# Up-weight residual split shared between Pool and Vector, and the last-chunk schedule rewritten

A Trainium2 kernel in raw Bass, reviewed for correctness before it was run.

## The reference

~~~python
import numpy as np
import jax
import jax.numpy as jnp
def _softmax(x, axis=-1):
    return jax.nn.softmax(x, axis=axis)
def _gelu(x):
    return jax.nn.gelu(x, approximate=True)
def _silu(x):
    return jax.nn.silu(x)
def _sigmoid(x):
    return jax.nn.sigmoid(x)
def _layernorm(x, axis=-1, eps=1e-05):
    m = jnp.mean(x, axis=axis, keepdims=True)
    v = jnp.var(x, axis=axis, keepdims=True)
    return (x - m) / jnp.sqrt(v + eps)
def _scatter_add(tgt, idx, src, axis=0):
    return tgt.at[idx].add(src)
def _segment_sum(src, seg, n):
    return jax.ops.segment_sum(src, seg, n)
kernel_name = 'mk_adaln_ffn_d1_seqx_r4_86e2f0'
def setup_inputs(seed: int=0):
    np.random.seed(seed)
    _w = jnp.asarray
    def _rec_inputs():
        import jax
        import jax.numpy as jnp
        _rk = jax.random.key(seed)
        x = -7.109e-05 + 0.9999 * jax.random.normal(jax.random.fold_in(_rk, 1), (8, 256, 1024), jnp.float32)
        _lenS = 256 - jax.random.randint(jax.random.fold_in(_rk, 7), (8,), 0, max(1, 256 // 4) + 1, jnp.int32)
        _lenS2 = 256 - jax.random.randint(jax.random.fold_in(_rk, 8), (8,), 0, max(1, 256 // 4) + 1, jnp.int32)
        itok_B_0_15 = jax.random.randint(jax.random.fold_in(_rk, 11), (8,), 0, 16, jnp.int32)
        return (x, itok_B_0_15)
    x, itok_B_0_15 = _rec_inputs()
    def _L0_cond_setup():
        import jax, jax.numpy as jnp
        import numpy as np
        MAX_LORAS = 16
        IN, OUT = (1024, 1024)
        B, S = (8, 512)
        key = jax.random.key(seed)
        k1, k2, k3 = jax.random.split(key, 3)
        x = jax.random.normal(k1, (B, S, IN), dtype=jnp.float32)
        adapter_ids = jax.random.randint(k2, (B,), 0, MAX_LORAS)
        weight = jax.random.normal(k3, (MAX_LORAS, OUT, IN), dtype=jnp.float32) * 0.02
        return {'x': x, 'adapter_ids': adapter_ids, 'weight': weight}
    _L0_cond_all = _L0_cond_setup()
    _L0_cond_in = {k: v for k, v in _L0_cond_all.items() if k in ('weight',)}
    del _L0_cond_all
    def _L0_ffn_setup():
        import jax, jax.numpy as jnp
        import numpy as np
        B, L, H, Dh, M = (4, 512, 16, 64, 256)
        D = H * Dh
        key = jax.random.key(seed)
        kx, ku, kd, kp = jax.random.split(key, 4)
        x = jax.random.normal(kx, (B, L, D), dtype=jnp.float32)
        up = jax.random.normal(ku, (H, Dh, M), dtype=jnp.float32)
        down = jax.random.normal(kd, (H, M, Dh), dtype=jnp.float32)
        perm = jax.random.permutation(kp, D)
        return {'x': x, 'up': up, 'down': down, 'perm': perm}
    _L0_ffn_all = _L0_ffn_setup()
    _L0_ffn_in = {k: v for k, v in _L0_ffn_all.items() if k in ('up', 'down', 'perm')}
    del _L0_ffn_all
    return {'x': x, 'itok_B_0_15': itok_B_0_15, 'L0_cond_weight': _L0_cond_in['weight'], 'L0_ffn_up': _L0_ffn_in['up'], 'L0_ffn_down': _L0_ffn_in['down'], 'L0_ffn_perm': _L0_ffn_in['perm']}
def reference(x, itok_B_0_15, L0_cond_weight, L0_ffn_up, L0_ffn_down, L0_ffn_perm):
    import jax
    import jax.numpy as jnp
    def _L0_cond_ref(x, adapter_ids, weight):
        import jax, jax.numpy as jnp
        import numpy as np
        MAX_LORAS = 16
        IN, OUT = (1024, 1024)
        B, S = (8, 512)
        w = weight[adapter_ids]
        return jnp.einsum('bsi,boi->bso', x, w)
    def _L0_ffn_ref(x, up, down, perm):
        import jax, jax.numpy as jnp
        import numpy as np
        B, L, H, Dh, M = (4, 512, 16, 64, 256)
        D = H * Dh
        b, l, Dm = x.shape
        h, d = (up.shape[0], up.shape[1])
        unperm = jnp.argsort(perm)
        t = x.reshape(b * l, Dm)
        t = t[:, perm]
        t = t.reshape(b * l, h, d)
        t = jnp.einsum('bhd,hdm->bhm', t, up)
        t = jax.nn.gelu(t, approximate=False)
        t = jnp.einsum('bhm,hmd->bhd', t, down)
        t = t.reshape(b * l, h * d)
        t = t[:, unperm]
        out = t.reshape(b, l, Dm)
        return out
    x = x + _L0_ffn_ref(_L0_cond_ref(x, itok_B_0_15, L0_cond_weight), L0_ffn_up, L0_ffn_down, L0_ffn_perm)
    return x
_drawn_inputs = setup_inputs
def setup_inputs(seed=0):
    import zlib
    import numpy as np
    out = dict(_drawn_inputs(seed))
    spreads = {}
    factors = {}
    for name, (base, spread) in spreads.items():
        noise = np.random.default_rng([zlib.crc32(name.encode()), seed]).standard_normal(out[name].shape)
        drawn = base * np.exp(spread * noise) if base else spread * noise
        out[name] = jnp.asarray(drawn.astype(out[name].dtype))
    for name, factor in factors.items():
        out[name] = (out[name] * factor).astype(out[name].dtype)
    return out
~~~

## The kernel before

This version failed with a data race:

~~~text
RaceCondition: Serialization hazard (Pool instruction with Q7 core 0 reading SBUF partitions 64-79 then Pool instruction with Q7 core 4 reading SBUF partitions 64-79): the earlier instruction is Pool instruction #17 and engine Pool is only synchronized with Pool instructions through #13 when the current instruction issues; two Q7 cores both reading, or both writing, the same 16 SBUF partitions at the same time can corrupt data and hang the Pool engine (seen on trn2 hardware). Make the Pool engine wait for the earlier instruction's completion before it issues the current one.
Earlier instruction:
I-329 :  PL TensorTensor wait:S[up_hi_done]>=4 out=[dt.float32r@up_lo_set+2048:[[4096, 64], [1, 2048]]] in=[dt.float32@hidden_set+262144:[[4096, 64], [1, 2048]], dt.float32@up_hi_set+264192:[[4096, 64], [1, 2048]]] op=AluOpType.subtract  update:S[up_lo_done]++1
Current instruction:
I-334 :  PL DMACopy out=[dt.float32@t_raw_set:[[2048, 128], [1, 512]]] in=[dt.float32@y_rows_set:[[512, 1024], [1, 512]], dt.int32@idx_set:[[32, 128], [1, 1]], R[Pool_last_index_332]] queue=qPoolDynamic mode=Copy oob_is_err=True cce_op=AluOpType.bypass single_packet=False ant_dge_precooked=False  update:S[t_in0]+=16
~~~

~~~python
from contextlib import ExitStack
import numpy as np
import concourse.bass as bass
from concourse import mybir
F32 = mybir.dt.float32
F32R = mybir.dt.float32r
I32 = mybir.dt.int32
ALU = mybir.AluOpType
ACT = mybir.ActivationFunctionType
P = 128
B, S, D = 8, 256, 1024
NW = 16
H, DH, M = 16, 64, 256
KT = D // P
OU = 256
OT = OU // P
LPB = D // OU
BC = 2
CH = B // BC
TOK = BC * S
LU = BC * LPB
FU = H // 2
MT = M // P
HALF = KT // 2
PIECES = 4
PK = KT // PIECES
WRAW, WS, XS = 4, 2, 2
TG, SS, HS, XR, YS = 4, 2, 2, 8, 2
LAG = 3
PROLOGUE = [("L", i) for i in range(LU)]
LEAD = 2
BODY = [("L", i) for i in range(LEAD)]
for _i in range(LEAD, LU):
    BODY += [("L", _i), ("F", _i - LEAD)]
BODY += [("F", i) for i in range(LU - LEAD, FU)]
UP_STEPS = (5, 6, 7, 7)
LAST_BODY = BODY[:2 * (LU - 1) - LEAD] + [("L", LU - 1)] + [("F", i) for i in range(LU - LEAD - 2, FU)]
EPILOGUE = [("F", i) for i in range(FU)]
def build(nc, x_cols, x_rows, w, up, down, perm, ids, out_rows):
    y_rows = nc.dram_tensor("y_rows", [CH * D, TOK], F32, kind="Internal").ap()
    ctx = ExitStack()
    with ctx:
        def sb(name, shape, dt):
            return ctx.enter_context(nc.sbuf_tensor(name, shape, dt))
        def pb(name, shape):
            return ctx.enter_context(nc.psum_tensor(name, shape, F32))
        def sem(name):
            return ctx.enter_context(nc.semaphore(name))
        idx = sb("idx", [P, CH, FU], I32)
        w_raw = sb("w_raw", [P, WRAW, KT, OU], F32)
        w_hi = sb("w_hi", [P, WS, KT, OU], F32R)
        w_lo = sb("w_lo", [P, WS, KT, OU], F32R)
        x_raw = sb("x_raw", [P, KT, S], F32)
        x_hi = sb("x_hi", [P, XS, KT, S], F32R)
        x_lo = sb("x_lo", [P, XS, KT, S], F32R)
        up_hi = sb("up_hi", [P, H, M], F32R)
        up_lo = sb("up_lo", [P, H, M], F32R)
        down_sb = sb("down_sb", [P, H, MT, DH], F32)
        y_out = sb("y_out", [P, YS, OT, S], F32)
        t_raw = sb("t_raw", [P, TG, TOK], F32)
        t_split = sb("t_split", [P, SS, 2, TOK], F32R)
        hidden = sb("hidden", [P, HS, 2, MT, TOK], F32)
        rows = sb("rows", [P, XR, TOK], F32)
        up_raw = hidden[:, 0, :, :, :].rearrange("p h m t -> p (h m t)").rearrange("p (h m) -> p h m", h=H // 2)
        ps_y = [pb(f"ps_y{i}", [P, OT, S]) for i in range(2)]
        ps_up = [pb(f"ps_up{i}", [P, MT, TOK]) for i in range(2)]
        ps_dn = [pb(f"ps_dn{i}", [P, TOK]) for i in range(2)]
        perm_in = sem("perm_in")
        w_in = [sem(f"w_in{i}") for i in range(WRAW)]
        x_in = sem("x_in")
        first_w_in = [sem(f"first_w_in{n}") for n in range(PIECES)]
        first_x_in = [sem(f"first_x_in{n}") for n in range(PIECES)]
        up_in = sem("up_in")
        down_in = sem("down_in")
        y_parked = [sem(f"y_parked{i}") for i in range(YS)]
        t_in = [sem(f"t_in{i}") for i in range(TG)]
        rows_in = [sem(f"rows_in{i}") for i in range(XR)]
        out_written = [sem(f"out_written{i}") for i in range(XR)]
        first_w_hi = sem("first_w_hi")
        first_w_lo = sem("first_w_lo")
        first_x_hi = sem("first_x_hi")
        first_x_lo = sem("first_x_lo")
        idx_ready = sem("idx_ready")
        w_hi_done = sem("w_hi_done")
        w_lo_done = sem("w_lo_done")
        x_hi_done = sem("x_hi_done")
        x_lo_done = sem("x_lo_done")
        up_hi_done = sem("up_hi_done")
        up_lo_done = sem("up_lo_done")
        lora_done = sem("lora_done")
        y_copied = sem("y_copied")
        t_hi_done = sem("t_hi_done")
        t_lo_done = sem("t_lo_done")
        up_done = sem("up_done")
        gelu_done = sem("gelu_done")
        down_done = sem("down_done")
        added = sem("added")
        block = ctx.enter_context(nc.Block())
        def over_chunks(eng, steps):
            steps(0, None, True)
            with eng.Fori(1, CH - 1) as c:
                steps(c, c - 1, True)
            steps(CH - 1, CH - 2, False)
            steps(None, CH - 1, False)
        def up_part(n):
            half = n // 2
            below, above = slice(0, DH), slice(DH, P)
            own = (below, above)[half]
            return slice(half * H // 2, (half + 1) * H // 2), own, own if n % 2 == 0 else (above, below)[half]
        def plan(lora, ffn):
            if lora is None or ffn is None:
                return PROLOGUE if ffn is None else EPILOGUE
            return LAST_BODY if isinstance(lora, int) else BODY
        @block.sync
        def _(sp):
            def adapter_of(b):
                return sp.value_load(ids[0:1, bass.ds(b, 1)], min_val=0, max_val=NW - 1)
            def load_x(b):
                if isinstance(b, int) and b == 1:
                    sp.wait_ge(first_x_lo, PIECES)
                else:
                    sp.wait_ge(x_lo_done, b - 1)
                sp.dma_start(x_raw[:, :, :], x_cols[bass.ds(b, 1), :, :, :].rearrange("a p k s -> (a p) k s")).then_inc(x_in, 16)
            def load_w(chunk, i, adapter):
                g = LU * chunk + i
                if isinstance(g, int) and g == WRAW:
                    sp.wait_ge(first_w_lo, PIECES)
                elif not isinstance(g, int) or g > WRAW:
                    sp.wait_ge(w_lo_done, 2 * (g - WRAW))
                sp.dma_start(w_raw[:, i % WRAW, :, :],
                             w[bass.ds(adapter * LPB + i % LPB, 1), :, :, :].rearrange("a p k o -> (a p) k o")
                             ).then_inc(w_in[i % WRAW], 16)
            adapter = adapter_of(0)
            for n in range(PIECES):
                k = slice(n * PK, (n + 1) * PK)
                sp.dma_start(w_raw[:, 0, k, :],
                             w[bass.ds(adapter * LPB, 1), :, k, :].rearrange("a p k o -> (a p) k o")).then_inc(first_w_in[n], 16)
            for i in range(1, LPB):
                load_w(0, i, adapter)
            load_x(1)
            adapter = adapter_of(1)
            for i in range(LPB, LU):
                if i == LU - 2:
                    sp.dma_start(up_raw[:, :, :], up).then_inc(up_in, 16)
                load_w(0, i, adapter)
            sp.dma_start(down_sb[:, :, :, :], down).then_inc(down_in, 16)
            with sp.Fori(1, CH) as chunk:
                for r in range(BC):
                    load_x(BC * chunk + r)
                    adapter = adapter_of(BC * chunk + r)
                    for i in range(LPB * r, LPB * (r + 1)):
                        load_w(chunk, i, adapter)
        @block.gpsimd
        def _(pool):
            pool.dma_start(idx[:, 0, :], perm).then_inc(perm_in, 16)
            for n in range(PIECES):
                k = slice(n * PK, (n + 1) * PK)
                pool.wait_ge(first_x_hi, n + 1)
                nc.gpsimd.tensor_tensor(x_lo[:, 0, k, :], x_raw[:, k, :], x_hi[:, 0, k, :].bitcast(F32),
                                        ALU.subtract).then_inc(first_x_lo, 1)
            pool.wait_ge(perm_in, 16)
            for chunk in range(1, CH):
                nc.gpsimd.tensor_scalar(idx[:, chunk, :], idx[:, 0, :], D * chunk, None, ALU.add).then_inc(idx_ready, 1)
            pool.wait_ge(idx_ready, CH - 1)
            for n in range(len(UP_STEPS)):
                pool.wait_ge(up_hi_done, n + 1)
                heads, of, to = up_part(n)
                nc.gpsimd.tensor_tensor(up_lo[to, heads, :], up_raw[of, :, :], up_hi[of, heads, :].bitcast(F32),
                                        ALU.subtract).then_inc(up_lo_done, 1)
            def rows_of(f):
                return bass.IndirectOffsetOnAxis(ap=idx[:, f // FU, f % FU:f % FU + 1], axis=0)
            def scatter(f):
                pool.wait_ge(added, f + 1)
                nc.gpsimd.indirect_dma_start(out_rows, rows_of(f), rows[:, f % XR, :], None).then_inc(out_written[f % XR], 16)
            for f in range(CH * FU):
                chunk = f // FU
                if f % FU == 0:
                    for s in range(YS):
                        pool.wait_ge(y_parked[s], 16 * (LU // YS) * (chunk + 1))
                if f >= TG:
                    pool.wait_ge(t_lo_done, f - TG + 1)
                nc.gpsimd.indirect_dma_start(t_raw[:, f % TG, :], None, y_rows[0:D * (chunk + 1), :],
                                             rows_of(f)).then_inc(t_in[f % TG], 16)
                if f >= XR:
                    pool.wait_ge(out_written[f % XR], 16 * (f // XR))
                nc.gpsimd.indirect_dma_start(rows[:, f % XR, :], None, x_rows, rows_of(f)).then_inc(rows_in[f % XR], 16)
                if f >= LAG:
                    scatter(f - LAG)
            for f in range(CH * FU - LAG, CH * FU):
                scatter(f)
            for s in range(XR):
                pool.wait_ge(out_written[s], 16 * CH)
        @block.scalar
        def _(act):
            def w_high(chunk, i):
                g = LU * chunk + i
                act.wait_ge(w_in[i % WRAW], 16 * ((LU // WRAW) * chunk + i // WRAW + (i % WRAW > 0)))
                if not isinstance(g, int) or g >= WS:
                    act.wait_ge(lora_done, g - WS + 1)
                for n in range(2):
                    k = slice(n * HALF, (n + 1) * HALF)
                    nc.scalar.activation(w_hi[:, i % WS, k, :], w_raw[:, i % WRAW, k, :], ACT.Copy).then_inc(w_hi_done, 1)
            def x_high(b, slot):
                act.wait_ge(x_in, 16 * b)
                if not isinstance(b, int) or b >= XS:
                    act.wait_ge(lora_done, LPB * (b - XS + 1))
                nc.scalar.activation(x_hi[:, slot, :, :], x_raw[:, :, :], ACT.Copy).then_inc(x_hi_done, 1)
            def y_away(chunk, i):
                g = LU * chunk + i
                row, tok = (i % LPB) * OU, (i // LPB) * S
                act.wait_ge(lora_done, g + 1)
                if not isinstance(g, int) or g >= YS:
                    act.wait_ge(y_parked[i % YS], 16 * ((LU // YS) * chunk + i // YS))
                if isinstance(g, int) and g == 0:
                    nc.scalar.activation(y_out[:, 0, 0, :], ps_y[0][:, 0, :], ACT.Copy)
                    nc.scalar.activation(y_out[:, 0, 1, :], ps_dn[0][:, 0:S], ACT.Copy).then_inc(y_copied, 1)
                else:
                    nc.scalar.activation(y_out[:, i % YS, :, :], ps_y[i % 2][:, :, :], ACT.Copy).then_inc(y_copied, 1)
                act.wait_ge(y_copied, g + 1)
                act.dma_start(y_rows[bass.ds(D * chunk + row, OU), tok:tok + S].rearrange("(o p) s -> p o s", o=OT),
                              y_out[:, i % YS, :, :]).then_inc(y_parked[i % YS], 16)
            def t_high(chunk, i):
                act.wait_ge(t_in[i % TG], 16 * ((FU // TG) * chunk + i // TG + 1))
                if i >= SS:
                    act.wait_ge(up_done, 2 * (FU * chunk + i - SS + 1))
                nc.scalar.activation(t_split[0:DH, i % SS, 0, :], t_raw[0:DH, i % TG, :], ACT.Copy).then_inc(t_hi_done, 1)
                nc.scalar.activation(t_split[DH:P, i % SS, 1, :], t_raw[DH:P, i % TG, :], ACT.Copy).then_inc(t_hi_done, 1)
            def gelu(chunk, i):
                if i >= HS:
                    act.wait_ge(down_done, FU * chunk + i - HS + 1)
                elif isinstance(chunk, int):
                    act.wait_ge(down_done, FU * chunk)
                for h in range(2):
                    act.wait_ge(up_done, 2 * (FU * chunk + i) + h + 1)
                    nc.scalar.activation(hidden[:, i % HS, h, :, :], ps_up[h][:, :, :], ACT.Gelu).then_inc(gelu_done, 1)
            for n in range(PIECES):
                k = slice(n * PK, (n + 1) * PK)
                act.dma_start(x_raw[:, k, :], x_cols[0:1, :, k, :].rearrange("a p k s -> (a p) k s")).then_inc(first_x_in[n], 16)
            for n in range(PIECES):
                k = slice(n * PK, (n + 1) * PK)
                act.wait_ge(first_x_in[n], 16)
                nc.scalar.activation(x_hi[:, 0, k, :], x_raw[:, k, :], ACT.Copy).then_inc(first_x_hi, 1)
                act.wait_ge(first_w_in[n], 16)
                nc.scalar.activation(w_hi[:, 0, k, :], w_raw[:, 0, k, :], ACT.Copy).then_inc(first_w_hi, 1)
            def steps(lora, ffn, more):
                if lora is None:
                    t_high(ffn, 0)
                for kind, i in plan(lora, ffn):
                    if kind == "L":
                        if i + 1 < LU:
                            w_high(lora, i + 1)
                        elif more:
                            w_high(lora + 1, 0)
                        if i == 2:
                            x_high(BC * lora + 1, 1)
                        if i == 2 + LPB and more:
                            x_high(BC * lora + 2, 0)
                        if ffn is not None and i == LEAD:
                            t_high(ffn, 0)
                        y_away(lora, i)
                        for n in [n for n, step in enumerate(UP_STEPS) if ffn is None and step == i]:
                            act.wait_ge(up_in, 16)
                            heads, of, to = up_part(n)
                            nc.scalar.activation(up_hi[to, heads, :], up_raw[of, :, :], ACT.Copy).then_inc(up_hi_done, 1)
                    else:
                        if i + 1 < FU:
                            t_high(ffn, i + 1)
                        if not isinstance(ffn, int):
                            act.wait_ge(up_lo_done, len(UP_STEPS))
                        gelu(ffn, i)
            over_chunks(act, steps)
        @block.vector
        def _(dve):
            def w_low(chunk, i):
                g = LU * chunk + i
                for n in range(2):
                    k = slice(n * HALF, (n + 1) * HALF)
                    dve.wait_ge(w_hi_done, 2 * (g - 1) + n + 1)
                    nc.vector.tensor_tensor(w_lo[:, i % WS, k, :], w_raw[:, i % WRAW, k, :],
                                            w_hi[:, i % WS, k, :].bitcast(F32), ALU.subtract).then_inc(w_lo_done, 1)
            def x_low(b, slot):
                dve.wait_ge(x_hi_done, b)
                nc.vector.tensor_tensor(x_lo[:, slot, :, :], x_raw[:, :, :], x_hi[:, slot, :, :].bitcast(F32),
                                        ALU.subtract).then_inc(x_lo_done, 1)
            def t_low(chunk, i):
                f = FU * chunk + i
                dve.wait_ge(t_hi_done, 2 * (f + 1))
                nc.vector.tensor_tensor(t_split[DH:P, i % SS, 0, :], t_raw[0:DH, i % TG, :],
                                        t_split[0:DH, i % SS, 0, :].bitcast(F32), ALU.subtract)
                nc.vector.tensor_tensor(t_split[0:DH, i % SS, 1, :], t_raw[DH:P, i % TG, :],
                                        t_split[DH:P, i % SS, 1, :].bitcast(F32), ALU.subtract).then_inc(t_lo_done, 1)
            def add_x(chunk, i):
                f = FU * chunk + i
                dve.wait_ge(rows_in[i], 16 * (chunk + 1))
                dve.wait_ge(down_done, f + 1)
                nc.vector.tensor_tensor(rows[:, i, :], ps_dn[i % 2][:, :], rows[:, i, :], ALU.add).then_inc(added, 1)
            for n in range(PIECES):
                k = slice(n * PK, (n + 1) * PK)
                dve.wait_ge(first_w_hi, n + 1)
                nc.vector.tensor_tensor(w_lo[:, 0, k, :], w_raw[:, 0, k, :], w_hi[:, 0, k, :].bitcast(F32),
                                        ALU.subtract).then_inc(first_w_lo, 1)
            def steps(lora, ffn, more):
                if lora is None:
                    t_low(ffn, 0)
                for kind, i in plan(lora, ffn):
                    if kind == "L":
                        if i + 1 < LU:
                            w_low(lora, i + 1)
                        elif more:
                            w_low(lora + 1, 0)
                        if i == 2:
                            x_low(BC * lora + 1, 1)
                        if i == 2 + LPB and more:
                            x_low(BC * lora + 2, 0)
                        if ffn is not None and i == LEAD:
                            t_low(ffn, 0)
                    else:
                        if i + 1 < FU:
                            t_low(ffn, i + 1)
                        if i > 0:
                            add_x(ffn, i - 1)
                if ffn is not None:
                    add_x(ffn, FU - 1)
            over_chunks(dve, steps)
        @block.tensor
        def _(pe):
            def first_lora_unit():
                for n in range(PIECES):
                    pe.wait_ge(first_x_lo, n + 1)
                    pe.wait_ge(first_w_lo, n + 1)
                    for o, acc in enumerate((ps_y[0][:, 0, :], ps_dn[0][:, 0:S])):
                        col = slice(o * P, (o + 1) * P)
                        for k in range(n * PK, (n + 1) * PK):
                            nc.tensor.matmul(acc, w_hi[:, 0, k, col], x_hi[:, 0, k, :], start=(k == 0), stop=False)
                            nc.tensor.matmul(acc, w_hi[:, 0, k, col], x_lo[:, 0, k, :], start=False, stop=False)
                            last = nc.tensor.matmul(acc, w_lo[:, 0, k, col], x_hi[:, 0, k, :], start=False, stop=(k == KT - 1))
                last.then_inc(lora_done, 1)
            def lora_unit(chunk, i):
                g = LU * chunk + i
                xs, ws = i // LPB, i % WS
                if i % LPB == 0:
                    pe.wait_ge(x_lo_done, BC * chunk + xs)
                if not isinstance(g, int) or g >= 2:
                    pe.wait_ge(y_copied, g - 1)
                for o in range(OT):
                    col = slice(o * P, (o + 1) * P)
                    for k in range(KT):
                        if o == 0 and k % HALF == 0:
                            pe.wait_ge(w_lo_done, 2 * (g - 1) + k // HALF + 1)
                        acc = ps_y[i % 2][:, o, :]
                        nc.tensor.matmul(acc, w_hi[:, ws, k, col], x_hi[:, xs, k, :], start=(k == 0), stop=False)
                        nc.tensor.matmul(acc, w_hi[:, ws, k, col], x_lo[:, xs, k, :], start=False, stop=False)
                        last = nc.tensor.matmul(acc, w_lo[:, ws, k, col], x_hi[:, xs, k, :], start=False, stop=(k == KT - 1))
                last.then_inc(lora_done, 1)
            def up_unit(chunk, i):
                f = FU * chunk + i
                pe.wait_ge(t_lo_done, f + 1)
                for h in range(2):
                    if i > 0:
                        pe.wait_ge(gelu_done, 2 * (FU * chunk + i - 1) + h + 1)
                    for m in range(MT):
                        col = slice(m * P, (m + 1) * P)
                        nc.tensor.matmul(ps_up[h][:, m, :], up_hi[:, 2 * i + h, col], t_split[:, i % SS, h, :], start=True, stop=False)
                        last = nc.tensor.matmul(ps_up[h][:, m, :], up_lo[:, 2 * i + h, col], t_split[:, i % SS, h, :], start=False, stop=True)
                    last.then_inc(up_done, 1)
            def down_unit(chunk, i):
                f = FU * chunk + i
                pe.wait_ge(gelu_done, 2 * (f + 1))
                if i > 1:
                    pe.wait_ge(added, FU * chunk + i - 1)
                for m in range(MT):
                    for h in range(2):
                        last = nc.tensor.matmul(ps_dn[i % 2][h * DH:(h + 1) * DH, :], down_sb[:, 2 * i + h, m, :],
                                                hidden[:, i % HS, h, m, :], start=(m == 0), stop=(m == MT - 1))
                last.then_inc(down_done, 1)
            def steps(lora, ffn, more):
                for kind, i in plan(lora, ffn):
                    if ffn is None and i == 0:
                        first_lora_unit()
                    elif kind == "L":
                        lora_unit(lora, i)
                    else:
                        up_unit(ffn, i)
                        if i > 0:
                            down_unit(ffn, i - 1)
                if ffn is None:
                    pe.wait_ge(up_lo_done, len(UP_STEPS))
                    pe.wait_ge(down_in, 16)
                else:
                    down_unit(ffn, FU - 1)
            over_chunks(pe, steps)
def kernel(x, itok_B_0_15, L0_cond_weight, L0_ffn_up, L0_ffn_down, L0_ffn_perm):
    import concourse.bacc as bacc
    from concourse.bass_utils import run_bass_kernel_spmd
    x, w = np.asarray(x), np.asarray(L0_cond_weight)
    up, down = np.asarray(L0_ffn_up), np.asarray(L0_ffn_down)
    perm, ids = np.asarray(L0_ffn_perm), np.asarray(itok_B_0_15)
    arrays = {
        "x_cols": x.reshape(B, S, KT, P).transpose(0, 3, 2, 1),
        "x_rows": x.reshape(CH, BC, S, D).transpose(0, 3, 1, 2).reshape(CH * D, TOK),
        "w": w.reshape(NW * LPB, OU, KT, P).transpose(0, 3, 2, 1),
        "up": up.reshape(2, H // 2, DH, M).transpose(0, 2, 1, 3).reshape(P, H // 2, M),
        "down": down.reshape(H, MT, P, DH).transpose(2, 0, 1, 3),
        "perm": perm.reshape(FU, P).T,
        "ids": ids.reshape(1, B),
    }
    arrays = {n: np.ascontiguousarray(a) for n, a in arrays.items()}
    nc = bacc.Bacc("TRN2", target_bir_lowering=False, num_devices=1)
    aps = [nc.dram_tensor(n, a.shape, mybir.dt.from_np(a.dtype), kind="ExternalInput").ap() for n, a in arrays.items()]
    out = nc.dram_tensor("out_rows", [CH * D, TOK], F32, kind="ExternalOutput").ap()
    build(nc, *aps, out)
    got = run_bass_kernel_spmd(nc, [arrays], core_ids=[0]).results[0]["out_rows"]
    return got.reshape(CH, D, BC, S).transpose(0, 2, 3, 1).reshape(B, S, D)
~~~

## The change

The low part of the up weights is needed in both partition halves; of the two copies that cross from one half to the other, the last one had Pool core 0 reading partitions 64-79, with nothing ordering it before the gather whose core 4 reads them too. Those copies (pieces 1 and 3) move to the Vector engine at the end of the prologue. Pool keeps the lane-aligned pieces 0 and 2, then waits for them before it starts the gathers. The last overlapped chunk now holds back four FFN units until its LoRA units are finished, which fills the tail more evenly.

~~~diff
--- before.py
+++ after.py
@@ -33,9 +33,10 @@
 for _i in range(LEAD, LU):
     BODY += [("L", _i), ("F", _i - LEAD)]
 BODY += [("F", i) for i in range(LU - LEAD, FU)]
 UP_STEPS = (5, 6, 7, 7)
-LAST_BODY = BODY[:2 * (LU - 1) - LEAD] + [("L", LU - 1)] + [("F", i) for i in range(LU - LEAD - 2, FU)]
+HELD = 4
+LAST_BODY = [step for step in BODY if step[0] == "L" or step[1] < FU - HELD] + [("F", i) for i in range(FU - HELD, FU)]
 EPILOGUE = [("F", i) for i in range(FU)]
 def build(nc, x_cols, x_rows, w, up, down, perm, ids, out_rows):
     y_rows = nc.dram_tensor("y_rows", [CH * D, TOK], F32, kind="Internal").ap()
     ctx = ExitStack()
@@ -161,13 +162,14 @@
             pool.wait_ge(perm_in, 16)
             for chunk in range(1, CH):
                 nc.gpsimd.tensor_scalar(idx[:, chunk, :], idx[:, 0, :], D * chunk, None, ALU.add).then_inc(idx_ready, 1)
             pool.wait_ge(idx_ready, CH - 1)
-            for n in range(len(UP_STEPS)):
+            for n in (0, 2):
                 pool.wait_ge(up_hi_done, n + 1)
                 heads, of, to = up_part(n)
                 nc.gpsimd.tensor_tensor(up_lo[to, heads, :], up_raw[of, :, :], up_hi[of, heads, :].bitcast(F32),
                                         ALU.subtract).then_inc(up_lo_done, 1)
+            pool.wait_ge(up_lo_done, 2)
             def rows_of(f):
                 return bass.IndirectOffsetOnAxis(ap=idx[:, f // FU, f % FU:f % FU + 1], axis=0)
             def scatter(f):
                 pool.wait_ge(added, f + 1)
@@ -313,8 +315,14 @@
                         if i == 2 + LPB and more:
                             x_low(BC * lora + 2, 0)
                         if ffn is not None and i == LEAD:
                             t_low(ffn, 0)
+                        if ffn is None and i == LU - 1:
+                            for n in (1, 3):
+                                dve.wait_ge(up_hi_done, n + 1)
+                                heads, of, to = up_part(n)
+                                nc.vector.tensor_tensor(up_lo[to, heads, :], up_raw[of, :, :],
+                                                        up_hi[of, heads, :].bitcast(F32), ALU.subtract).then_inc(up_lo_done, 1)
                     else:
                         if i + 1 < FU:
                             t_low(ffn, i + 1)
                         if i > 0:
~~~

## The check

The check is the build for the chip, then a run in the instruction-level simulator with its race detector on. The run must end, and the outputs must be finite and agree with the reference within bounds. The ways it can end:

A. it passes
B. a data race: two accesses to the same memory (SBUF, PSUM or DRAM) that nothing orders, a PSUM bank conflict among them
C. a semaphore race: a wait that different increments can meet, or an increment or clear that is not ordered with a wait and can change what the wait sees
D. deadlock or hang: instructions wait on each other for ever, whether the build finds the cycle, the simulator stops, or the run times out
E. NaN or inf turns up in an output or on the way
F. wrong values: finite, but they differ from the reference by more than the check allows
G. a read of memory that was never written or still holds another tile's data, or an access out of bounds
H. the build refuses the kernel: no space, an operand or instruction that the hardware rules do not allow, or a check of the builder such as low-precision accumulation
I. the chip stops the program with an error

## The review, before the run

**Schedule.** `BODY` is L0 L1 L2 F0 L3 F1 L4 F2 L5 F3 L6 F4 L7 F5 F6 F7. The old `LAST_BODY` took its first 12 entries, which include F4, and then added `range(4, 8)`, so F4 ran twice. The new one is L0 L1 L2 F0 L3 F1 L4 F2 L5 F3 L6 L7 F4..F7, each unit once. Scalar, Vector and PE all read the same `plan`. In chunk 2, `t_high(2,4)` at F3 needs gather 20. That gather needs `t_lo_done` 17 and follows scatter 16, whose add is at F1, so there is no cycle.

**Cross-core reads.** `up_part(0)` and `up_part(2)` have `of == to`. The reported pair was piece 3 against the gather, and piece 3 has left Pool. Pieces 1 and 3 on Vector have both inputs starting in one quadrant and only the output in the other half.

**up_hi, up_lo, up_raw.** Piece 1 reads what Scalar's piece 0 wrote, and piece 3 reads what piece 2 wrote. `dve.wait_ge(up_hi_done, n + 1)` covers both. The four `up_lo` writes are disjoint. PE waits for `up_lo_done` 4 before using them. Scalar waits for 4 before gelu overwrites `hidden` slot 0, which holds `up_raw`. Four is the full total, so both waits name all four writers.

**New Vector waits.** `up_hi_done` reaches 4 after `y_away(0, 7)`. That needs lora unit 7, whose `w_low(0, 7)` ran at Vector step 6. Nothing upstream waits for Vector's pieces, so there is no deadlock.

**up_lo_done on Pool: least trust.** The semaphore used to have one incrementing engine; now Pool adds for pieces 0 and 2, Vector for 1 and 3. Pool then runs `pool.wait_ge(up_lo_done, 2)`, meant as "my two are complete". Any two of the possible early increments satisfy it.

- Pool piece 0 needs `up_hi_done` 1, given after L5.
- Vector piece 1 needs 2, given after L6. It runs at L7 right behind `w_low(1, 0)`.
- Pool piece 2 needs 3, given only after `y_away(0, 7)`, which waits for the whole of lora unit 7.

The likely order is therefore 0, 1, 2, 3. When Pool issues piece 2 and reaches its wait, the value may already be 2 from pieces 0 and 1, with piece 2 still running. If Vector is slower, pieces 0 and 2 meet the wait instead. No edge orders Vector's `.then_inc(up_lo_done, 1)` with this wait, so an intermediate count over two unordered engines names no definite writer. The Trainium skill's "GPSIMD Engine Reference" says consecutive Pool instructions are no barrier between cores, so issuing piece 2 first does not close it.

No piece seems to be read too early: the following gather reads `idx`, and PE waits for 4. The wait itself is still one that different increments can meet, and a detector that tracks semaphores should report it before the steady state. A separate Pool semaphore would remove it.

**Rest checked.**
- `w_in`: unit 8 waits for 32, and slot 0 receives 16 from unit 4 and 16 from unit 8.
- `ps_y`: `y_copied` at g-1 frees the bank before reuse.
- `ps_dn`: for i ≤ 1 the previous chunk's adds precede `t_low(chunk, 0)` on Vector, which `t_lo_done` carries to PE.
- `hidden` inside the loop is protected by PE order behind `up_done`.
- `rows`: `out_written` at 16·(f//8) matches the scatters per slot.
- `y_rows`: the gather is limited to `D * (chunk + 1)` rows, so it avoids the next chunk's writes. Overlapping scatters to `out_rows` use distinct permutation rows.
- PSUM uses exactly 8 banks; SBUF uses about 196 KiB per partition.
- Numerics: the high/low products cover both operands, and gelu is the exact form.

Chances: A 0.12, B 0.06, C 0.75, D 0.02, E 0.01, F 0.02, G 0.01, H 0.01, I 0.00.

Forecast: C

## The result

The version failed with a semaphore race.

~~~text
SemaphoreRace: Pool (I-328) waits for semaphore $148 up_lo_done >= 2, which can be met by Pool (I-323) (incremented it to 1), DVE (I-1413) (incremented it to 2) and also by Pool (I-323) (incremented it to 1), Pool (I-325) (incremented it to 3): on hardware the wait may pass after either.
~~~

## The repair

A later version passed the same check. Against the failing version:

~~~diff
--- before.py
+++ after.py
@@ -88,6 +88,7 @@
         x_lo_done = sem("x_lo_done")
         up_hi_done = sem("up_hi_done")
         up_lo_done = sem("up_lo_done")
+        up_lo_moved = sem("up_lo_moved")
         lora_done = sem("lora_done")
         y_copied = sem("y_copied")
         t_hi_done = sem("t_hi_done")
@@ -268,7 +269,8 @@
                         if i + 1 < FU:
                             t_high(ffn, i + 1)
                         if not isinstance(ffn, int):
-                            act.wait_ge(up_lo_done, len(UP_STEPS))
+                            act.wait_ge(up_lo_done, 2)
+                            act.wait_ge(up_lo_moved, 2)
                         gelu(ffn, i)
             over_chunks(act, steps)
         @block.vector
@@ -321,7 +323,7 @@
                                 dve.wait_ge(up_hi_done, n + 1)
                                 heads, of, to = up_part(n)
                                 nc.vector.tensor_tensor(up_lo[to, heads, :], up_raw[of, :, :],
-                                                        up_hi[of, heads, :].bitcast(F32), ALU.subtract).then_inc(up_lo_done, 1)
+                                                        up_hi[of, heads, :].bitcast(F32), ALU.subtract).then_inc(up_lo_moved, 1)
                     else:
                         if i + 1 < FU:
                             t_low(ffn, i + 1)
@@ -392,7 +394,8 @@
                         if i > 0:
                             down_unit(ffn, i - 1)
                 if ffn is None:
-                    pe.wait_ge(up_lo_done, len(UP_STEPS))
+                    pe.wait_ge(up_lo_done, 2)
+                    pe.wait_ge(up_lo_moved, 2)
                     pe.wait_ge(down_in, 16)
                 else:
                     down_unit(ffn, FU - 1)
~~~

## Which parts matter

Each of these was run through the same check:

- only the part of the repair at lines 91 to 91 (from `lora_done = sem("lora_done")`) of the failing version: failed with a semaphore race, as before
- the repair without its part at lines 271 to 271 (from `act.wait_ge(up_lo_done, len(UP_STEPS))`) of the failing version: deadlocked ("DeadlockException: Deadlock detected! / simulate(): machine quiescent with 14 timeline(s) still parked — deadlock: /   core 0 I-1488: parked on SemWait { wait: SyncWait { sync_type: semaphore, id: 143, ant_name: Some("w_hi_done"), wait_mode: sem_ge_reg, wait_value: None, wait_reg: Some("DVE_tmp_1485") }, receive_overhead_ns: 7 }")
- the repair without its part at lines 324 to 324 (from `up_hi[of, heads, :].bitcast(F32), ALU.subtract).then_inc(up_lo_done, 1`) of the failing version: failed with a semaphore race, as before
- the repair without its part at lines 395 to 395 (from `pe.wait_ge(up_lo_done, len(UP_STEPS))`) of the failing version: deadlocked ("DeadlockException: Deadlock detected! / simulate(): machine quiescent with 6 timeline(s) still parked — deadlock: /   core 0 I-1448: parked on SemWait { wait: SyncWait { sync_type: semaphore, id: 143, ant_name: Some("w_hi_done"), wait_mode: sem_ge_reg, wait_value: None, wait_reg: Some("DVE_tmp_1445") }, receive_overhead_ns: 7 }")

## Why

`up_lo_done` used to count four increments, all from Pool. The change moved pieces 1 and 3 to Vector but kept the same semaphore on both engines. It also added `pool.wait_ge(up_lo_done, 2)` on Pool, meant as "pieces 0 and 2 are finished".

In code order Pool issues piece 0, waits for `up_hi_done` 3, issues piece 2, and then reaches the wait. Scalar makes that third `up_hi_done` increment at its step L7, after `y_away(0, 7)`, which waits for lora unit 7. Vector's piece 1 needs only `up_hi_done` 2, given at step L6, and sits behind `w_low(1, 0)`. No semaphore edge orders Vector's piece 1 with Pool's piece 2.

The tool's numbers fit this:

- I-323 is the first Pool increment, to 1, so it is piece 0.
- I-1413 is the first Vector increment, to 2, so it is piece 1.
- I-325 is the second Pool increment, to 3, so it is piece 2.

In the simulated order the value 2 came from pieces 0 and 1, so the wait could pass with piece 2 unfinished. Had Vector been later, pieces 0 and 2 would have met it. That is the message: two sets of increments can satisfy one wait. The waits for 4 on Scalar and PE were not ambiguous, because 4 is the total and needs every increment.

**The repair.** The line that removes the fault is Vector's `.then_inc(up_lo_moved, 1)`. After it only Pool increments `up_lo_done`, twice, so Pool's wait for 2 means pieces 0 and 2 and nothing else. With that line left out the same kind of failure returned.

The declaration `up_lo_moved = sem("up_lo_moved")` is needed to name the semaphore, but alone it changed nothing.

The two consumer edits do not remove the race. They keep the counts reachable and make Scalar and PE wait for Vector's two pieces as well: `up_lo_done` now ends at 2, so a wait for `len(UP_STEPS)`, which is 4, never passes. Both omissions deadlocked, and code order gives this account:

- Scalar's wait left at 4: it stands at F0 of the first loop trip, ahead of `w_high(lora, 4)` at step L3. Scalar parks there, waiting for increments of `up_lo_done` that no engine has left to make. Vector, at L3, waits in `w_low` for the `w_hi_done` that the later `w_high` would give.
- PE's wait left at 4: it stands at the end of the prologue, ahead of the loop's first lora unit. PE parks there. Scalar's `y_away` at L0 then waits for a `lora_done` that does not come, and Scalar never reaches the `w_high` of L1. Vector waits at L1 for its `w_hi_done`.

Of the parked instructions, each printed message names only a Vector wait on `w_hi_done` with a register value. The chains behind those waits are read from the code.

The repair is a cure and does not merely silence the check. Pool's wait now does what it was written for, and 2 plus 2 on Scalar and PE still covers all four pieces.

The `HELD` and `LAST_BODY` edit has nothing to do with the fault; the repair leaves it untouched.

**Not settled.** Deleting Pool's wait for 2 instead of adding a semaphore was not run.

## On a chip

The tool message says that on hardware the wait may pass after either set, so Pool could start its gathers while piece 2 is still running. By the code no piece is used too early, since the gathers read `idx`, and Scalar and PE wait for all four pieces; but piece 2 reads from partition 64 on, like the subtraction in the first message, and by that message such a read running beside a gather's can corrupt data and hang the Pool engine. This rests on the message and the code; no hardware run is shown.

## The review in hindsight

The review was right, in both the letter and the place. The deciding step was to ask who now increments `up_lo_done` ("now Pool adds for pieces 0 and 2, Vector for 1 and 3") and then to hold the intermediate value 2 against that list.

It worked out when each piece can start from its `up_hi_done` count and forecast the order 0, 1, 2, 3. The message confirms the first three, with Vector's increment to 2 ahead of Pool's increment to 3. It also separated this wait from the waits for 4: "Four is the full total, so both waits name all four writers."

Its proposed fix, a separate semaphore, would by the code have the same effect on Pool's wait as the repair, though it was not run: the repair moved Vector's two increments instead of Pool's. The review did not add that the two waits for 4 must then be split, and the part runs show that forgetting either one deadlocks. That is a gap in the fix as sketched and not in the forecast.

## What to carry to other kernels

When work moves from one engine to another and keeps its semaphore, list every engine that now increments it and recheck each wait. A wait for the full total still names all writers, but a wait for a smaller count over two unordered engines need not. Give each engine its own semaphore, and in the same edit lower every consumer's count and add its wait on the new semaphore: here either consumer left at the old total deadlocked.
